# A change to a kernel

A Trainium2 kernel in raw Bass. Each change is traced through the code before it is run; then its result is given, and at the end why.

## The kernel

This version passes the check below. Parts that the changes do not touch are left out, as marked.

~~~python
import concourse.bass as bass
from concourse import mybir
from contextlib import ExitStack
F32 = mybir.dt.float32
F16 = mybir.dt.float16
I32 = mybir.dt.int32
U32 = mybir.dt.uint32
ALU = mybir.AluOpType
ACT = mybir.ActivationFunctionType
AX_X = mybir.AxisListType.X
# ... lines 11 to 16 stand in the diff
    B, _, S = ctxT.shape
    KD = D // P
    TT = S // P
    TILES = TOKENS // P
    H = 16
    DH = D // H
    G = 4
    NG = H // G
    VW = DH + 1
    KS_ROWS = 3 * DH
    SLOTS = NG * TT
    _, NE = gate.shape
    HID = w0.shape[2]
    KH = HID // P
    REGION = TOKENS
    NT = (2 * TOKENS + NE * (P - 1)) // P
    SPARE = (NE - 1) * REGION + NT * P
    SCORE_SCALE = 1.0 / (float(DH) ** 0.5 * WSCALE * WSCALE)
    with ExitStack() as ctx:
        def sb(name, shape, dt):
            return ctx.enter_context(nc.sbuf_tensor(name, shape, dt))
        def psum(name, shape, dt=F32):
            return ctx.enter_context(nc.psum_tensor(name, shape, dt))
        def sem(name):
            return ctx.enter_context(nc.semaphore(name))
        ident = sb("ident", [P, P], F32)
        WE = sb("WE", [P, NE, 6, KD * HID], F16)
        last_expert = WE[:, NE - 1, :, :].rearrange("p a n -> p (a n)")
        X = sb("X", [P, TILES, D], F32)
        stage = sb("stage", [P, 4, KD, D], F32)
        wh = sb("wh", [P, 4, KD, D], F16)
        wl = sb("wl", [P, 4, KD, D], F16)
        bq_s = sb("bq_s", [P, 2, 2], F32)
        bv_b = sb("bv_b", [P, D], F32)
        bo_b = sb("bo_b", [P, D], F32)
# ... lines 52 to 54 left out
        st6 = sb("st6", [P, TILES, 6], F32)
        mv = sb("mv", [P, TILES, 2], F32)
        sd = sb("sd", [P, TILES], F32)
        nw = sb("nw", [P, 2, TILES], F32)
        rstd = sb("rstd", [P, TILES], F32)
        xn = sb("xn", [P, TT, D], F32)
        xth = sb("xth", [P, KD, S], F16)
        xtl = sb("xtl", [P, KD, S], F16)
        c32 = sb("c32", [P, KD, S], F32)
        cth = last_expert[:, 4096:5120].rearrange("p (k s) -> p k s", k=KD)
        ctl = last_expert[:, 5120:6144].rearrange("p (k s) -> p k s", k=KD)
# ... lines 66 to 80 stand in the diff
        earlier = sb("earlier", [P, P], F16)
        ones = sb("ones", [P, P], F16)
        iota_e = sb("iota_e", [P, NE], F32)
        iota_t = sb("iota_t", [1, NT], F32)
        entry = sb("entry", [P, TILES, 2, 2], I32)
        weight = entry[:, :, :, 1].bitcast(F32)
        lg = sb("lg", [P, TT, NE], F32)
        m8 = sb("m8", [P, TT, 8], F32)
        i8 = sb("i8", [P, TT, 8], U32)
        idf = sb("idf", [P, TT, 2], F32)
        pick = sb("pick", [P, 2, TILES, NE], F32)
        both = sb("both", [P, TT, NE], F16)
# ... lines 93 to 97 left out
        chosen = sb("chosen", [P, TT, NE], F32)
        slot = sb("slot", [P, 2, TILES], I32)
        cnt = sb("cnt", [P, NE], F32)
        cnt_i = sb("cnt_i", [P, 2, NE], I32)
        ntile = sb("ntile", [P, NE], F32)
# ... lines 103 to 114 stand in the diff
        ysb = Ef[:, 2560:3072].rearrange("p (b n) -> p b n", b=2)
# ... lines 116 to 121 stand in the diff
        rows_d = nc.dram_tensor("rows_by_token", (TOKENS + P, D), F32, kind="Internal").ap()
        slot_d = nc.dram_tensor("entry_by_slot", (SPARE, 2), I32, kind="Internal").ap()
        SC = psum("SC", [P, 2, 2, S])
        PV = psum("PV", [P, S])
        NB = 3
        WB = psum("WB", [P, NB, 512])
        HB = SC
        TX, TM, YB = WB[:, 0, :], WB[:, 1, :], (WB[:, 2, :], PV)
# ... lines 130 to 137 left out
        s_vone = sem("value_ones_set")
        s_wh = sem("weight_high_parts_made")
        s_wl = sem("weight_low_parts_made")
# ... lines 141 to 145 left out
        s_xn = sem("rows_normalised")
        s_xbo = sem("output_bias_added")
        s_fill = sem("work_bank_filled")
        s_free = sem("work_bank_emptied")
        s_dve = sem("vector_step_done")
        s_pool = sem("pool_step_done")
        s_stack = [sem(f"group{g}_stacked") for g in range(NG)]
# ... lines 153 to 158 stand in the diff
        s_gate = sem("router_weights_loaded")
        s_gsplit = sem("router_weights_split")
        s_slotno = sem("slot_numbers_made")
        s_const = sem("router_constants_made")
        s_zero = sem("token_table_cleared")
# ... lines 164 to 170 left out
        s_xn2 = sem("expert_input_normalised")
        s_share = sem("choices_weighed")
        s_slot = sem("slots_numbered")
        s_idput = sem("tokens_placed")
# ... lines 175 to 197 left out
        slot_units = {s: [] for s in range(-1, B * SLOTS + 12)}
        def place(s, *unit):
            slot_units[s].append(unit)
        for b in range(B):
            base = SLOTS * (b - 1)
            at = (lambda o: -1) if b == 0 else (lambda o: base + o)
            if b == 0:
                for c in range(2):
                    place(-1, "k", b, c)
            for k in range(KD):
                place(at(0 + k), "xt", b, k)
            for c in range(2):
                if b:
                    place(at(2 + c), "k", b, c)
                place(at(2 + c), "q", b, c)
            for h in range(2):
                place(at(4 + h), "v", b, h)
        early = {(0, 0): (-1, -1), (0, 1): (0, 2), (0, 2): (2, 5), (0, 3): (5, 8)}
        for b in range(B):
            for g in range(NG):
                home = SLOTS * b + 4 * g
                first, last = early.get((b, g), (home - 10, home - 7))
                for n in range(TT * G):
                    place(first + (last - first + 1) * n // (TT * G), "max", b, g, n // G, n % G)
                place(last, "mt", b, g)
                place(home + 5, "ot", b, g)
# ... lines 224 to 236 stand in the diff
            eng.wait_ge(s_free, number[unit] + 1)
        def part_slot(n):
            return 3 * n + 1
        def context_slot(b):
            return SLOTS * (b - 2) + 7
# ... lines 242 to 247 left out
        def _(sp):
            xr = x.rearrange("(t p) d -> p t d", p=P)
            sp.dma_start(X[:, 0:TT, :], xr[:, 0:TT, :]).then_inc(s_x0, 16)
# ... lines 251 to 256 left out
            sp.dma_start(X[:, TT:TILES, :], xr[:, TT:TILES, :]).then_inc(s_x, 16)
            for t, v in ((bv_b, bv), (bo_b, bo)):
                sp.dma_start(t[:, :], v.rearrange("(a n) -> a n", a=1).broadcast_to([P, D])).then_inc(s_small, 16)
            sp.dma_start(g32[:, :, :], gate.rearrange("(k p) n -> p k n", p=P)).then_inc(s_gate, 16)
            for n, v in enumerate((g_xattn, g_ffn)):
                sp.dma_start(gains[:, n:n + 1], v.rearrange("(a n) -> a n", a=1).broadcast_to([P, 1])).then_inc(s_small, 16)
            def stack(b, g):
                if b:
                    sp.wait_ge(s_score, 2 * (SLOTS * (b - 1) + TT * (g + 1)))
                if g == 0:
                    emptied(sp, "q", b, 1)
                for r in range(2):
                    i = 2 * g + r
                    for t, (dst, parts) in enumerate(((QS, (0, 0, 1)), (KS, (0, 1, 0)))):
                        for o, hl in enumerate(parts):
                            row = 64 * r + DH * o
                            sp.dma_start(dst[row:row + DH, 2 * g:2 * g + 2, :],
                                         nat[DH * i:DH * i + DH, t, hl, :, :]).then_inc(s_stack[g], 16)
# ... lines 275 to 280 left out
            def store_rows(b, g):
                sp.wait_ge(s_xn2, b + 1)
                sp.dma_start(rows_d[0:TOKENS, :].rearrange("(t p) d -> p t d", p=P)[:, TT * b:TT * (b + 1), :],
                             xn[:, :, :]).then_inc(s_rows, 16)
            def clear(b, g):
                sp.wait_ge(s_empty, 1)
                sp.wait_ge(s_const, 1)
                sp.dma_start(slot_d.rearrange("(p n) a -> p n a", p=P), empty).then_inc(s_zero, 16)
                sp.dma_start(rows_d[TOKENS:TOKENS + P, :], nil).then_inc(s_zero, 16)
                sp.dma_start(out[TOKENS:TOKENS + P, :], nil).then_inc(s_zero, 16)
            def store_base(b, g):
                emptied(sp, "wo", b, 1)
                sp.dma_start(out[0:TOKENS, :].rearrange("(t p) d -> p t d", p=P)[:, TT * b:TT * (b + 1), :],
# ... lines 294 to 301 stand in the diff
                    jobs.append((early.get((b, g), (0, home - 7))[1], 1, maxima, b, g))
            for _, _, job, b, g in sorted(jobs, key=lambda j: (j[0], j[1], j[3], j[4])):
                job(b, g)
            def load_entries(i, lane):
                at = sp.value_load(tile_s[0:1, bass.ds(i, 1)], min_val=0, max_val=SPARE - P)
                if since(i, NL):
                    sp.wait_ge(s_ids[lane], (i - lane) * (16 // NL))
                sp.dma_start(filled[:, bass.ds(i, 1), :], slot_d[bass.ds(at, P), :].rearrange(
                    "p (a c) -> p a c", a=1)).then_inc(s_ids[lane], 16)
            sp.wait_ge(s_idput, 16 * 2 * TILES)
# ... lines 312 to 314 left out
            whole = NT // NL * NL
# ... lines 316 to 318 left out
            for i in range(whole, NT):
                load_entries(i, i % NL)
            sp.wait_ge(s_base, 16 * B)
            sp.wait_ge(s_add, 16 * NT)
        @block.gpsimd
        def _(pool):
            steps = [0]
            def step(ins):
                steps[0] += 1
                ins.then_inc(s_pool, 1)
                pool.wait_ge(s_pool, steps[0])
            pool.dma_start(c32[:, :, :], ctxT[0].rearrange("(k p) s -> p k s", p=P)).then_inc(s_ctx, 16)
            step(nc.gpsimd.memset(ident[:, :], 0.0))
            nc.gpsimd.affine_select(out=ident[:, :], in_=ident[:, :], compare_op=ALU.not_equal, fill=1.0,
                                    base=0, pattern=[[-1, P]], channel_multiplier=1).then_inc(s_ident, 1)
            pool.wait_ge(s_ident, 1)
            nc.gpsimd.memset(KS[32:64, :, :], -MSCALE).then_inc(s_vone, 1)
# ... lines 336 to 343 stand in the diff
            def constants():
                step(nc.gpsimd.memset(ones[:, :], 1.0))
                step(nc.gpsimd.memset(earlier[:, :], 1.0))
                step(nc.gpsimd.affine_select(out=earlier[:, :], in_=earlier[:, :], compare_op=ALU.is_gt, fill=0.0,
# ... lines 348 to 350 left out
                step(nc.gpsimd.iota(iota_t[:, :], pattern=[[1, NT]], base=0, channel_multiplier=0,
# ... lines 352 to 354 left out
                nc.gpsimd.iota(entry[:, :, :, 0], pattern=[[P, TILES], [0, 2]], base=0,
                               channel_multiplier=1).then_inc(s_const, 1)
            def load_part(n):
                e, m = divmod(n, 3)
                src = (w0, w1, wo)[m][e]
                pool.dma_start(part_stage(n).rearrange("p (k n) -> p k n", n=src.shape[1]),
# ... lines 361 to 370 stand in the diff
                pool.wait_ge(s_wsplit, n + 1)
                load_part(n + 2)
            def low_context(b):
                pool.wait_ge(s_cth, b + 1)
                nc.gpsimd.tensor_tensor(ctl[:, :, :], c32[:, :, :], cth[:, :, :], ALU.subtract).then_inc(s_ctsplit, 1)
                if b + 1 < B:
                    pool.wait_ge(s_ctsplit, b + 1)
                    pool.dma_start(c32[:, :, :], ctxT[b + 1].rearrange("(k p) s -> p k s", p=P)).then_inc(s_ctx, 16)
            def output_bias(b):
                pool.wait_ge(s_xn, b + 1)
                if b == 0:
                    pool.wait_ge(s_bias, 1)
# ... lines 383 to 410 stand in the diff
                    pool.wait_ge(s_tx, i - 1)
                pool.indirect_dma_start(xg[:, i % 2, :], None, rows_d[:, :], bass.IndirectOffsetOnAxis(
                    filled[:, i, 0:1].bitcast(U32), 0)).then_inc(s_xg[i % 2], 16)
            def scatter(i):
# ... lines 415 to 417 left out
                pool.indirect_dma_start(out[:, :], bass.IndirectOffsetOnAxis(filled[:, i, 0:1].bitcast(U32), 0),
                                        ysb[:, i % 2, :], None, compute_op=ALU.add).then_inc(s_add, 16)
            pool.wait_ge(s_rows, 16 * B)
            pool.wait_ge(s_base, 16 * B)
            pool.wait_ge(s_pv, B * SLOTS)
            LAG = 6
            for i in range(NT + LAG):
                if i < NT:
# ... lines 426 to 429 left out
        def _(act):
            def copy_output(act, q):
# ... lines 432 to 434 left out
                nc.scalar.activation(OT[:, q % 2, :], PV[:, :], ACT.Copy).then_inc(s_ot, 1)
# ... lines 436 to 438 left out
            def choice_exp(b):
                act.wait_ge(s_gap, b + 1)
                nc.scalar.activation(egap[:, :], gap[:, :], ACT.Exp).then_inc(s_egap, 1)
            def high_context(b):
                act.wait_ge(s_ctx, 16 * (b + 1))
                if b:
                    emptied(act, "v", b - 1, 1)
                nc.scalar.activation(cth[:, :, :], c32[:, :, :], ACT.Copy).then_inc(s_cth, 1)
            def high_part(n):
# ... lines 448 to 453 stand in the diff
            nc.scalar.activation(wh[:, 0:2, :, :], stage[:, 0:2, :, :], ACT.Copy, scale=WSCALE).then_inc(s_wh, 1)
            high_context(0)
            for n, (lo, hi) in enumerate(((0, TT), (TT, TILES))):
                act.wait_ge(s_stats, n + 1)
                nc.scalar.activation(sd[:, lo:hi], nw[:, 0, lo:hi], ACT.Sqrt).then_inc(s_sqrt, 1)
                if n == 0:
                    act.wait_ge(s_w2, 16 * 2)
                    nc.scalar.activation(wh[:, 2:4, :, :], stage[:, 2:4, :, :], ACT.Copy, scale=WSCALE).then_inc(s_wh, 1)
# ... lines 462 to 464 left out
            act.wait_ge(s_zero, 16 * 3)
            parts = {part_slot(n): n for n in range(3 * (NE - 1))}
            contexts = {context_slot(b): b for b in range(2, B)}
            for n in range(2 * B * SLOTS):
# ... lines 469 to 486 stand in the diff
                act.wait_ge(s_we[(3 * NE - 3 + n) % 2], 16 * ((3 * NE - 3 + n) // 2 + 1))
                if n == 0:
                    emptied(act, "v", B - 1, 1)
                nc.scalar.activation(WE[:, NE - 1, 2 * n, :], part_stage(3 * NE - 3 + n), ACT.Copy,
                                     scale=WSCALE).then_inc(s_last_high, 1)
            second_norm(B - 1)
            choice_exp(B - 1)
            def hidden(i, par):
# ... lines 495 to 497 left out
                nc.scalar.activation(silu[:, par, :], HB[:, par, 0, :], ACT.Silu, scale=1.0 / WSCALE).then_inc(s_silu, 1)
            def output(i, par):
# ... lines 500 to 502 left out
                nc.scalar.activation(ysb[:, par, :], YB[par][:, 0:D], ACT.Copy,
                                     scale=filled[:, bass.ds(i, 1), 1].bitcast(F32)).then_inc(s_ysb, 1)
            def expert_step(i, par):
                if not (isinstance(i, int) and i >= NT):
# ... lines 507 to 511 left out
            with act.Fori(4, NT - 1, 2) as i:
                for o in range(2):
                    expert_step(i + o, o)
            for i in range(NT - 1, NT + 2):
                expert_step(i, i % 2)
        @block.vector
        def _(dve):
            steps = [0]
            def step(ins):
                steps[0] += 1
                ins.then_inc(s_dve, 1)
                dve.wait_ge(s_dve, steps[0])
            def stats(lo, hi, ready):
                for t in range(lo, hi):
                    last = nc.vector.bn_stats(st6[:, t, :], X[:, t, :])
                step(last)
                for t in range(lo, hi):
                    last = nc.vector.bn_aggr(mv[:, t, :], st6[:, t, :])
                step(last)
                nc.vector.tensor_scalar(nw[:, 0, lo:hi], mv[:, lo:hi, 1], EPS, None, ALU.add).then_inc(ready, 1)
            def inverse_deviation(lo, hi, s_root, n):
                dve.wait_ge(s_root, n)
                v, a, r = nw[:, 0, lo:hi], nw[:, 1, lo:hi], rstd[:, lo:hi]
                step(nc.vector.reciprocal(r, sd[:, lo:hi]))
                step(nc.vector.tensor_tensor(a, r, r, ALU.mult))
# ... lines 537 to 543 stand in the diff
                else:
                    if b:
                        dve.wait_ge(s_fill, number["xt", b - 1, 1] + 1)
                    stored = b - 2
                if stored > 0:
# ... lines 549 to 556 stand in the diff
                return WB[:, n % NB, :]
            def split(high, low, src):
                step(nc.vector.tensor_copy(high, src))
                return nc.vector.tensor_tensor(low, src, high, ALU.subtract)
            def low_weights(n):
                dve.wait_ge(s_wh, n + 1)
                two = slice(2 * n, 2 * n + 2)
                nc.vector.scalar_tensor_tensor(out=wl[:, two, :, :].rearrange("p a k n -> p (a k n)"),
                                               in0=stage[:, two, :, :].rearrange("p a k n -> p (a k n)"), scalar=WSCALE,
                                               in1=wh[:, two, :, :].rearrange("p a k n -> p (a k n)"),
                                               op0=ALU.mult, op1=ALU.subtract).then_inc(s_wl, 1)
            def last_low(n):
                dve.wait_ge(s_last_high, n + 1)
# ... lines 570 to 575 stand in the diff
                    dve.wait_ge(s_slot, b)
                first = nc.vector.tensor_scalar(lg[:, :, :].rearrange("p t e -> p (t e)"), src[:, 0:TT * NE],
                                                1.0 / WSCALE, None, ALU.mult)
                step(first)
                for t in range(TT):
                    last = nc.vector.max(m8[:, t, :], lg[:, t, :])
                step(last)
                nc.vector.tensor_tensor(gap[:, :], m8[:, :, 1], m8[:, :, 0], ALU.subtract).then_inc(s_gap, 1)
# ... lines 584 to 587 left out
                for k in range(2):
                    last = nc.vector.tensor_tensor(
                        pick[:, k, TT * b:TT * (b + 1), :], iota_e[:, :].rearrange("p (a e) -> p a e", a=1).broadcast_to([P, TT, NE]),
                        idf[:, :, k:k + 1].broadcast_to([P, TT, NE]), ALU.is_equal)
                step(last)
                return nc.vector.tensor_tensor(both[:, :, :], pick[:, 0, TT * b:TT * (b + 1), :],
                                               pick[:, 1, TT * b:TT * (b + 1), :], ALU.add)
            def weigh_choices(b):
                dve.wait_ge(s_egap, b + 1)
                step(nc.vector.tensor_scalar(den[:, :], egap[:, :], 1.0, None, ALU.add))
                step(nc.vector.reciprocal(den[:, :], den[:, :]))
                step(nc.vector.tensor_scalar(weight[:, TT * b:TT * (b + 1), 0], den[:, :], tg[:, 1:2],
                                             1.0 / (WSCALE * WSCALE), ALU.mult, ALU.mult))
                nc.vector.tensor_tensor(weight[:, TT * b:TT * (b + 1), 1], weight[:, TT * b:TT * (b + 1), 0],
                                        egap[:, :], ALU.mult).then_inc(s_share, 1)
            def number_slots(b, src):
                ranks = src[:, 0:TT * NE].rearrange("p (t e) -> p t e", t=TT)
                step(nc.vector.tensor_tensor(slot_of[:, :, :], ranks, next_slot[:, :].rearrange(
                    "p (a e) -> p a e", a=1).broadcast_to([P, TT, NE]), ALU.add))
                for k in range(2):
                    step(nc.vector.tensor_tensor(chosen[:, :, :], slot_of[:, :, :],
                                                 pick[:, k, TT * b:TT * (b + 1), :], ALU.mult))
                    step(nc.vector.reduce_sum(slots_f[:, k, TT * b:TT * (b + 1)], chosen[:, :, :], AX_X))
                nc.vector.tensor_copy(slot[:, :, TT * b:TT * (b + 1)], slots_f[:, :, TT * b:TT * (b + 1)]).then_inc(s_slot, 1)
                dve.wait_ge(s_slot, b + 1)
                return nc.vector.tensor_tensor(next_slot[:, :], src[:, TT * NE:TT * NE + NE], next_slot[:, :], ALU.add)
            def list_tiles():
                emptied(dve, "rank", B - 1)
                one = slice(0, 1)
                step(nc.vector.scalar_tensor_tensor(out=cnt[:, :], in0=iota_e[:, :], scalar=-float(REGION),
                                                    in1=next_slot[:, :], op0=ALU.mult, op1=ALU.add))
                step(nc.vector.tensor_scalar(cnt_i[:, 0, :], cnt[:, :], float(P - 1), None, ALU.add))
# ... lines 620 to 624 left out
                while reach < NE:
                    a, z = cum[:, side, :], cum[:, 1 - side, :]
                    nc.vector.tensor_copy(z[:, 0:reach], a[:, 0:reach])
                    step(nc.vector.tensor_tensor(z[:, reach:NE], a[:, reach:NE], a[:, 0:NE - reach], ALU.add))
                    side, reach = 1 - side, 2 * reach
                wide = [1, NT, NE - 1]
                step(nc.vector.tensor_tensor(
                    before[:, 0, :, :], cum[one, side, 0:NE - 1].rearrange("p (a e) -> p a e", a=1).broadcast_to(wide),
                    iota_t[:, :].rearrange("p (t a) -> p t a", a=1).broadcast_to(wide), ALU.is_le))
                step(nc.vector.tensor_tensor(
                    before[:, 1, :, :], before[:, 0, :, :],
                    ntile[one, 0:NE - 1].rearrange("p (a e) -> p a e", a=1).broadcast_to(wide), ALU.mult))
                step(nc.vector.reduce_sum(tile_f[:, 0:2, :], before[:, :, :, :], AX_X))
                nc.vector.tensor_copy(tile_e[:, :], tile_f[:, 0, :])
                step(nc.vector.tensor_tensor(tile_f[:, 2, :], iota_t[:, :], tile_f[:, 1, :], ALU.subtract))
                step(nc.vector.tensor_scalar(tile_f[:, 2, :], tile_f[:, 2, :], float(P), None, ALU.mult))
                nc.vector.scalar_tensor_tensor(out=tile_s[:, :], in0=tile_f[:, 0, :], scalar=float(REGION),
                                               in1=tile_f[:, 2, :], op0=ALU.mult, op1=ALU.add).then_inc(s_tiles, 1)
            nc.vector.memset(PV[:, :], 0.0).then_inc(s_pz, 1)
# ... lines 644 to 646 left out
            step(nc.vector.tensor_scalar(bq_s[:, :, :], bq_s[:, :, :], WSCALE, None, ALU.mult))
            low_weights(0)
            inverse_deviation(0, TT, s_sqrt, 1)
            normalise(0, s_xn)
# ... lines 651 to 655 left out
            step(nc.vector.tensor_scalar(tg16[:, :], tg[:, :], 1.0 / WSCALE, None, ALU.mult))
            nc.vector.tensor_scalar(bo_b[:, :], bo_b[:, :], tg[:, 0:1], None, ALU.mult).then_inc(s_bias, 1)
            dve.wait_ge(s_gate, 16)
            step(nc.vector.tensor_scalar(gh[:, :, :], g32[:, :, :], WSCALE, None, ALU.mult))
            nc.vector.scalar_tensor_tensor(out=gl[:, :, :].rearrange("p k n -> p (k n)"),
# ... lines 661 to 671 stand in the diff
                    inverse_deviation(TT, TILES, s_sqrt, 2)
                if b == B - 1 and (kind, u[-1]) in (("at", 0), ("wo", 0), ("xt2", 0)):
# ... lines 674 to 682 stand in the diff
                    t, c = "qk".index(kind), u[2]
                    if b and t == 1 and c == 0:
                        for g in range(NG):
                            dve.wait_ge(s_stack[g], 16 * 12 * b)
                    high, low = nat[:, t, 0, c, :], nat[:, t, 1, c, :]
                    step(nc.vector.tensor_scalar(high, src, bq_s[:, t, c:c + 1], None, ALU.add))
                    last = nc.vector.scalar_tensor_tensor(out=low, in0=src, scalar=bq_s[:, t, c:c + 1], in1=high,
# ... lines 690 to 703 stand in the diff
                                                src, AX_X)
                elif kind == "mt":
                    g = u[2]
                    if b:
                        dve.wait_ge(s_mrow[g], 32 * b)
                    last = nc.vector.tensor_scalar(mrow[:, g, :], WB[0:G, n % NB, :], 1.0 / MSCALE, None, ALU.mult)
                elif kind == "ot":
                    g = u[2]
                    o = src.rearrange("p (t j w) -> p t j w", t=TT, j=G)
                    if b and g == 0:
                        dve.wait_ge(s_fill, number["at", b - 1, 1] + 1)
                    if b or g:
                        emptied(dve, "ot", b - (g == 0), (g - 1) % NG)
                    step(nc.vector.reciprocal(rec[:, :, :], o[:, :, :, DH]))
                    last = nc.vector.tensor_tensor(
                        att[:, :, G * DH * g:G * DH * (g + 1)].rearrange("p t (j d) -> p t j d", j=G),
                        o[:, :, :, 0:DH],
                        rec[:, :, :].rearrange("p t (j a) -> p t j a", a=1).broadcast_to([P, TT, G, DH]), ALU.mult)
                elif kind == "at":
                    last = split(ath[:, u[2], :], atl[:, u[2], :], src)
                elif kind == "wo":
                    if u[2] == 0:
                        dve.wait_ge(s_xbo, b + 1)
                    rows = X[:, TT * b + 2 * u[2]:TT * b + 2 * u[2] + 2, :].rearrange("p t d -> p (t d)")
                    last = nc.vector.scalar_tensor_tensor(out=rows, in0=src, scalar=tg16[:, 0:1], in1=rows,
                                                          op0=ALU.mult, op1=ALU.add)
                elif kind == "xt2":
                    last = split(ath[:, u[2], :], atl[:, u[2], :], src)
                elif kind == "gate":
                    last = choose(b, src, n)
                elif kind == "rank":
                    weigh_choices(b)
                    last = number_slots(b, src)
                last.then_inc(s_free, 1)
                if kind == "wo" and u[2] == 1:
                    dve.wait_ge(s_free, n + 1)
                    stats(TT * b, TT * (b + 1), s_stats2)
            list_tiles()
            def tile_split(i, par):
# ... lines 743 to 745 left out
                nc.vector.tensor_copy(xs[:, par, 0, :], TX[:, 0:D]).then_inc(s_xhigh, 1)
                dve.wait_ge(s_xhigh, i + 1)
                nc.vector.tensor_tensor(xs[:, par, 1, :], TX[:, 0:D], xs[:, par, 0, :], ALU.subtract).then_inc(s_xs, 1)
            def middle(i, par):
# ... lines 750 to 752 left out
                nc.vector.tensor_tensor(mid[:, par, :], HB[:, par, 1, :], silu[:, par, :], ALU.mult).then_inc(s_mid, 1)
            def middle_split(i, par):
# ... lines 755 to 759 left out
                nc.vector.tensor_tensor(ms[:, par, 1, :], TM, ms[:, par, 0, :], ALU.subtract).then_inc(s_ms, 1)
# ... lines 761 to 776 left out
        def _(pe):
# ... lines 778 to 782 left out
            def unit(u):
# ... lines 784 to 786 left out
                kind, b = u[0], u[1]
                if n >= NB:
                    pe.wait_ge(s_free, n - NB + 1)
                dst = WB[:, n % NB, :]
                if kind == "xt":
                    pe.wait_ge(s_xn, b + 1)
                    for t in range(TT):
                        last = nc.tensor.transpose(dst[:, P * t:P * (t + 1)], xn[:, t, P * u[2]:P * (u[2] + 1)], ident[:, :])
                elif kind in "qk":
# ... lines 796 to 800 left out
                    if b == 0:
                        pe.wait_ge(s_wh, 1)
                        pe.wait_ge(s_wl, 1)
# ... lines 804 to 807 left out
                elif kind == "v":
                    if b == 0:
                        pe.wait_ge(s_wh, 2)
                        pe.wait_ge(s_wl, 2)
# ... lines 812 to 816 left out
                elif kind == "max":
                    _, _, g, tt, j = u
# ... lines 819 to 821 left out
                    last = nc.tensor.matmul(dst, QS[64 * r:64 * r + KS_ROWS, pair, P * tt:P * (tt + 1)],
                                            KS[64 * r:64 * r + KS_ROWS, pair, :], start=True, stop=True)
                elif kind == "mt":
                    g = u[2]
                    emptied(pe, "max", b, g, TT - 1, G - 1)
                    for t in range(TT):
                        last = nc.tensor.transpose(dst[0:G, P * t:P * (t + 1)], mx[:, g % 2, t, :], ident[:, :])
                elif kind == "ot":
# ... lines 830 to 833 left out
                elif kind == "at":
# ... lines 835 to 837 left out
                elif kind == "wo":
                    emptied(pe, "at", b, 1)
                    for tt in range(2):
                        tok = slice(P * (2 * u[2] + tt), P * (2 * u[2] + tt + 1))
                        for k in range(KD):
                            last = three(dst[:, D * tt:D * (tt + 1)], ath[:, k, tok], atl[:, k, tok],
                                         wh[:, 3, k, :], wl[:, 3, k, :], k == 0, k == KD - 1)
                elif kind == "xt2":
                    pe.wait_ge(s_xn2, b + 1)
                    for t in range(TT):
                        last = nc.tensor.transpose(dst[:, P * t:P * (t + 1)], xn[:, t, P * u[2]:P * (u[2] + 1)], ident[:, :])
                elif kind == "gate":
                    emptied(pe, "xt2", b, 1)
                    if b == 0:
                        pe.wait_ge(s_gsplit, 1)
                    for t in range(TT):
                        for k in range(KD):
                            last = three(dst[:, NE * t:NE * (t + 1)], ath[:, k, P * t:P * (t + 1)],
                                         atl[:, k, P * t:P * (t + 1)], gh[:, k, :], gl[:, k, :], k == 0, k == KD - 1)
                elif kind == "rank":
                    emptied(pe, "gate", b)
# ... lines 859 to 865 left out
            def scores(n):
                s, pp = divmod(n, 2)
                b, s = divmod(s, SLOTS)
                g, st = divmod(s, TT)
                if (st, pp) == (0, 0):
                    pe.wait_ge(s_mrow[g], 32 * (b + 1))
                if n >= 2:
                    pe.wait_ge(s_exp, n - 1)
                for r in range(2):
                    rows = slice(64 * r, 64 * r + KS_ROWS + 1)
                    last = nc.tensor.matmul(SC[:, n % 2, r, :], KS[rows, 2 * g + pp, P * st:P * (st + 1)],
                                            QS[rows, 2 * g + pp, :], start=True, stop=True)
                last.then_inc(s_score, 1)
# ... lines 879 to 895 stand in the diff
            scores(0)
            scores(1)
            for s in range(B * SLOTS):
# ... lines 899 to 911 stand in the diff
            def turn_tile(i, par):
                pe.wait_ge(s_xg[par], i * 8 - 8 * par + 16)
                if since(i, 1):
                    pe.wait_ge(s_xs, i)
                for k in range(KD):
                    last = nc.tensor.transpose(TX[:, P * k:P * (k + 1)], xg[:, par, P * k:P * (k + 1)], ident[:, :])
                last.then_inc(s_tx, 1)
            def hidden(i, par, e):
# ... lines 920 to 922 left out
                for k in range(KD):
                    xh, xl = (xs[:, par, h, P * k:P * (k + 1)] for h in range(2))
                    for m in range(2):
                        high, low = (WE[:, bass.ds(e, 1), 2 * m + h, HID * k:HID * (k + 1)].rearrange(
                            "p a n -> p (a n)") for h in range(2))
                        last = three(HB[:, par, m, :], xh, xl, high, low, k == 0, k == KD - 1)
# ... lines 929 to 936 left out
            def output(i, par, e):
# ... lines 938 to 940 left out
                for k in range(KH):
                    mh, ml = (ms[:, par, h, P * k:P * (k + 1)] for h in range(2))
                    high, low = (WE[:, bass.ds(e, 1), 4 + h, D * k:D * (k + 1)].rearrange(
                        "p a n -> p (a n)") for h in range(2))
                    last = three(YB[par][:, 0:D], mh, ml, high, low, k == 0, k == KH - 1)
                last.then_inc(s_y, 1)
            def expert(i):
                return pe.value_load(tile_e[0:1, bass.ds(i, 1)], min_val=0, max_val=NE - 1)
# ... lines 949 to 951 left out
            def expert_step(i, par):
                if not (isinstance(i, int) and i >= NT):
                    hidden(i, par, expert(i))
                if not (isinstance(i, int) and i >= NT - 1):
                    turn_tile(i + 1, 1 - par)
                if since(i, 1) and not (isinstance(i, int) and i > NT):
# ... lines 958 to 963 left out
            with pe.Fori(4, NT - 1, 2) as i:
                for o in range(2):
                    expert_step(i + o, o)
            for i in range(NT - 1, NT + 2):
                expert_step(i, i % 2)
_NAMES = ["x", "ctxT", "g_xattn", "g_ffn", "wq", "bq", "wk", "bk", "wv", "bv", "woT", "bo", "gate", "w0", "w1", "wo"]
def kernel(x, ctx_1024, g_xattn, g_ffn, L0_xattn_Wq, L0_xattn_bq, L0_xattn_Wk, L0_xattn_bk, L0_xattn_Wv, L0_xattn_bv,
# ... lines 971 to 977 left out
    B, S, D = x.shape
    H, _, DH = L0_xattn_Wq.shape
# ... lines 980 to 1002 left out
~~~

## The check

Each version is built for the chip and then run in the instruction-level simulator with its race detector on. The run must end, and the outputs must be finite and agree with the reference within bounds. A version can fail by a data race, a semaphore race, a deadlock, NaN or inf, wrong values, a read of memory that it has not written, or a refusal by the build. The simulator fills memory that was never written with NaN and refuses most reads of bytes that still belong to an earlier tile.

## Change 1, to the kernel above

~~~diff
--- before.py
+++ after.py
@@ -11,6 +11,8 @@
 P = 128
 EPS = 1e-5
 WSCALE = 16.0
+EVEN_AT, ODD_AT = 0.5, 1.0
+EXP_BIAS = 8 * 0.6931471805599453
 MSCALE = 256.0
 def program(nc, x, ctxT, g_xattn, g_ffn, wq, bq, wk, bk, wv, bv, woT, bo, gate, w0, w1, wo, out):
     TOKENS, D = x.shape
@@ -66,15 +68,16 @@
         nat = sb("nat", [P, 2, 2, 2, S], F16)
         QS = last_expert[:, 0:4096].rearrange("p (h s) -> p h s", h=H // 2)
         KS = sb("KS", [P, H // 2, S], F16)
-        V = sb("V", [P, 2, TT, H, VW], F32)
+        V = sb("V", [P, 2, 2, TT, H, VW], F16)
+        v32 = xn[:, :, :].rearrange("p (h t) d -> p h (t d)", h=2)
         mx = sb("mx", [P, 2, TT, G], F32)
         mrow = sb("mrow", [G, NG, S], F16)
-        E = sb("E", [P, 4, 2, S], F32)
+        E = sb("E", [P, 2, 2, S], F32)
+        EP = sb("EP", [P, 4, 2, 2, S], F16)
         OT = sb("OT", [P, 2, S], F32)
         rec = sb("rec", [P, TT, G], F32)
         att = sb("att", [P, TT, D], F32)
-        ath = sb("ath", [P, KD, S], F16)
-        atl = sb("atl", [P, KD, S], F16)
+        ath, atl = xth, xtl
         g32 = sb("g32", [P, KD, NE], F32)
         gh = sb("gh", [P, KD, NE], F16)
         gl = sb("gl", [P, KD, NE], F16)
@@ -103,12 +106,11 @@
         cum = sb("cum", [P, 2, NE], F32)
         attf = att[:, :, :].rearrange("p t d -> p (t d)")
         before = attf[0:1, 0:2 * NT * (NE - 1)].rearrange("p (a t e) -> p a t e", a=2, t=NT)
-        tile_f = sb("tile_f", [1, 3, NT], F32)
+        tile_f = attf[0:1, 2 * NT * (NE - 1):2 * NT * (NE - 1) + 3 * NT].rearrange("p (a t) -> p a t", a=3)
         tile_e = sb("tile_e", [1, NT], I32)
         tile_s = sb("tile_s", [1, NT], I32)
         slots_f = sb("slots_f", [P, 2, TILES], F32)
-        filled = sb("filled", [P, NT, 2], I32)
-        Ef = E[:, :, :, :].rearrange("p a b n -> p (a b n)")
+        Ef = EP[:, :, :, :, :].rearrange("p a h b n -> p (a h b n)").bitcast(F32)
         xg = Ef[:, 0:512].rearrange("p (b d) -> p b d", b=2)
         silu = Ef[:, 512:1536].rearrange("p (b n) -> p b n", b=2)
         mid = Ef[:, 1536:2560].rearrange("p (b n) -> p b n", b=2)
@@ -116,6 +118,7 @@
         natf = nat[:, :, :, :, :].rearrange("p a b c n -> p (a b c n)")
         xs = natf[:, 0:1024].rearrange("p (b h n) -> p b h n", b=2, h=2)
         ms = natf[:, 1024:3072].rearrange("p (b h n) -> p b h n", b=2, h=2)
+        filled = Ef[:, 3072:3072 + 2 * NT].bitcast(I32).rearrange("p (t a) -> p t a", a=2)
         empty = Ef[:, 0:2 * (SPARE // P)].bitcast(I32).rearrange("p (n a) -> p n a", a=2)
         slot_no = Ef[:, 512:512 + SPARE // P].bitcast(I32)
         nil = Ef[:, 1024:1024 + D]
@@ -153,6 +156,8 @@
         s_mrow = [sem(f"group{g}_maxima_placed") for g in range(NG)]
         s_score = sem("scores_done")
         s_exp = sem("exponentials_done")
+        s_even = sem("even_heads_exponentials_split")
+        s_odd = sem("odd_heads_exponentials_split")
         s_pv = sem("values_weighted")
         s_ot = sem("attention_output_copied")
         s_pz = sem("output_bank_zeroed")
@@ -224,13 +229,13 @@
         for b in range(B):
             end = SLOTS * (b + 1)
             for c in range(2):
-                place(end + 2, "at", b, c)
+                place(end + 4, "at", b, c)
             for h in range(2):
-                place(end + 3, "wo", b, h)
+                place(end + 5, "wo", b, h)
             for k in range(KD):
-                place(end + 5, "xt2", b, k)
-            place(end + 6, "gate", b)
-            place(end + 8, "rank", b)
+                place(end + 7, "xt2", b, k)
+            place(end + 8, "gate", b)
+            place(end + 10, "rank", b)
         order = [u for s in sorted(slot_units) for u in slot_units[s]]
         number = {u: n for n, u in enumerate(order)}
         def emptied(eng, *unit):
@@ -294,8 +299,8 @@
                              X[:, TT * b:TT * (b + 1), :]).then_inc(s_base, 16)
             jobs = [(-2, 3, clear, 0, 0)]
             for b in range(B):
-                jobs.append((SLOTS * (b + 1) + 5, 2, store_rows, b, 0))
-                jobs.append((SLOTS * (b + 1) + 6, 3, store_base, b, 0))
+                jobs.append((SLOTS * (b + 1) + 7, 2, store_rows, b, 0))
+                jobs.append((SLOTS * (b + 1) + 8, 3, store_base, b, 0))
                 for g in range(NG):
                     home = SLOTS * b + 4 * g
                     jobs.append((home - 12 if b else -2, 0, stack, b, g))
@@ -336,8 +341,10 @@
             pool.wait_ge(s_vone, 1)
             nc.gpsimd.memset(KS[96:128, :, :], -MSCALE).then_inc(s_vone, 1)
             pool.wait_ge(s_vone, 2)
-            nc.gpsimd.memset(V[:, :, :, :, :], 1.0).then_inc(s_vone, 1)
+            nc.gpsimd.memset(V[:, :, 0, :, :, :], WSCALE).then_inc(s_vone, 1)
             pool.wait_ge(s_vone, 3)
+            nc.gpsimd.memset(V[:, :, 1, :, :, :], 0.0).then_inc(s_vone, 1)
+            pool.wait_ge(s_vone, 4)
             step(nc.gpsimd.memset(nil, 0.0))
             step(nc.gpsimd.memset(empty, 0))
             nc.gpsimd.iota(slot_no, pattern=[[1, SPARE // P]], base=0, channel_multiplier=SPARE // P).then_inc(s_slotno, 1)
@@ -361,10 +368,6 @@
                                src.rearrange("(k p) n -> p k n", p=P)).then_inc(s_we[n % 2], 16)
             def low_part(n):
                 e, m = divmod(n, 3)
-                if n == 0:
-                    pool.wait_ge(s_wl, 2)
-                    load_part(0)
-                    load_part(1)
                 pool.wait_ge(s_w16, n + 1)
                 nc.gpsimd.tensor_tensor(WE[:, e, 2 * m + 1, :], part_stage(n), WE[:, e, 2 * m, :],
                                         ALU.subtract).then_inc(s_wsplit, 1)
@@ -383,28 +386,38 @@
                 rows = X[:, TT * b:TT * (b + 1), :]
                 nc.gpsimd.tensor_tensor(rows, rows, bo_b[:, :].rearrange("p (a d) -> p a d", a=1).broadcast_to([P, TT, D]),
                                         ALU.add).then_inc(s_xbo, 1)
-            def place_entries(b):
-                pool.wait_ge(s_slot, b + 1)
-                if b == 0:
+            def place_entries(t):
+                pool.wait_ge(s_slot, t // TT + 1)
+                if t == 0:
                     pool.wait_ge(s_zero, 16 * 3)
-                for t in range(TT * b, TT * (b + 1)):
-                    for k in range(2):
-                        pool.indirect_dma_start(slot_d[:, :], bass.IndirectOffsetOnAxis(slot[:, k, t:t + 1].bitcast(U32), 0),
-                                                entry[:, t, k, :], None).then_inc(s_idput, 16)
+                for k in range(2):
+                    pool.indirect_dma_start(slot_d[:, :], bass.IndirectOffsetOnAxis(slot[:, k, t:t + 1].bitcast(U32), 0),
+                                            entry[:, t, k, :], None).then_inc(s_idput, 16)
+            def split_odd(n):
+                pool.wait_ge(s_exp, n + 1)
+                nc.gpsimd.tensor_tensor(EP[:, n % 4, 1, 1, :], E[:, n % 2, 1, :], EP[:, n % 4, 0, 1, :],
+                                        ALU.subtract).then_inc(s_odd, 1)
             low_context(0)
             constants()
-            jobs = [(part_slot(n), 0, low_part, n) for n in range(3 * (NE - 1))]
+            pool.wait_ge(s_wl, 2)
+            load_part(0)
+            load_part(1)
+            jobs = [(part_slot(n) + 1, 0, low_part, n) for n in range(3 * (NE - 1))]
+            for n in range(2 * B * SLOTS):
+                jobs.append((n / 2, -1, split_odd, n))
             for b in range(B):
                 if b:
                     jobs.append((context_slot(b), 1, low_context, b))
                 jobs.append((SLOTS * (b - 1) + 3, 2, output_bias, b))
                 if b < B - 1:
-                    jobs.append((SLOTS * (b + 1) + 9, 3, place_entries, b))
+                    for t in range(TT):
+                        jobs.append((SLOTS * (b + 1) + 11 + t, 3, place_entries, TT * b + t))
             for _, _, job, arg in sorted(jobs, key=lambda j: j[0:2]):
                 job(arg)
             pool.wait_ge(s_last_low, 1)
             load_part(3 * NE - 1)
-            place_entries(B - 1)
+            for t in range(TILES - TT, TILES):
+                place_entries(t)
             def gather(i):
                 pool.wait_ge(s_ids[i % NL], 16 * (i // NL + 1))
                 if i >= 2:
@@ -448,6 +461,7 @@
                 e, m = divmod(n, 3)
                 act.wait_ge(s_we[n % 2], 16 * (n // 2 + 1))
                 nc.scalar.activation(WE[:, e, 2 * m, :], part_stage(n), ACT.Copy, scale=WSCALE).then_inc(s_whigh, 1)
+            def scaled_part(n):
                 act.wait_ge(s_whigh, n + 1)
                 nc.scalar.activation(part_stage(n), part_stage(n), ACT.Copy, scale=WSCALE).then_inc(s_w16, 1)
             act.wait_ge(s_w, 16 * 2)
@@ -469,18 +483,25 @@
                 act.wait_ge(s_score, n + 1)
                 if n >= 4:
                     act.wait_ge(s_pv, (n - 4) // 2 + 1)
-                nc.scalar.activation(E[:, n % 4, :, :], SC[:, n % 2, :, :], ACT.Exp,
+                if n >= 2:
+                    act.wait_ge(s_even, n - 1)
+                    act.wait_ge(s_odd, n - 1)
+                nc.scalar.activation(E[:, n % 2, :, :], SC[:, n % 2, :, :], ACT.Exp, bias=EXP_BIAS,
+                                     scale=SCORE_SCALE)
+                nc.scalar.activation(EP[:, n % 4, 0, :, :], SC[:, n % 2, :, :], ACT.Exp, bias=EXP_BIAS,
                                      scale=SCORE_SCALE).then_inc(s_exp, 1)
                 s, half = divmod(n, 2)
-                if half == 1 and s % TT == 0 and s:
+                if half == 0 and s % TT == 1 and s > 1:
                     copy_output(act, s // TT - 1)
+                if half == 0 and s - 1 in parts:
+                    scaled_part(parts[s - 1])
                 if half == 1 and s in contexts:
                     high_context(contexts[s])
                 if half == 1 and s in parts:
                     high_part(parts[s])
-                if half == 1 and s >= SLOTS and s % SLOTS == 4:
+                if half == 1 and s >= SLOTS and s % SLOTS == 6:
                     second_norm(s // SLOTS - 1)
-                if half == 1 and s >= SLOTS and s % SLOTS == 7:
+                if half == 1 and s >= SLOTS and s % SLOTS == 9:
                     choice_exp(s // SLOTS - 1)
             copy_output(act, B * NG - 1)
             for n in range(3):
@@ -537,7 +558,9 @@
                 step(nc.vector.tensor_tensor(a, a, v, ALU.mult))
                 step(nc.vector.tensor_scalar(a, a, -0.5, 1.5, ALU.mult, ALU.add))
                 step(nc.vector.tensor_tensor(r, r, a, ALU.mult))
-            def normalise(b, ready):
+            def normalise(b, ready, n=0):
+                if n:
+                    dve.wait_ge(s_free, n)
                 if ready is s_xn2:
                     dve.wait_ge(s_fill, number["xt", min(b + 2, B - 1), 1] + 1)
                     stored = b
@@ -549,8 +572,8 @@
                     dve.wait_ge(s_fill, number["xt2", stored - 1, 1] + 1)
                     dve.wait_ge(s_rows, 16 * stored)
                 for t in range(TT):
-                    n = TT * b + t
-                    last = nc.vector.tensor_scalar(xn[:, t, :], X[:, n, :], mv[:, n, 0:1], rstd[:, n:n + 1],
+                    at = TT * b + t
+                    last = nc.vector.tensor_scalar(xn[:, t, :], X[:, at, :], mv[:, at, 0:1], rstd[:, at:at + 1],
                                                    ALU.subtract, ALU.mult)
                 last.then_inc(ready, 1)
             def bank(n):
@@ -570,6 +593,10 @@
                 nc.vector.scalar_tensor_tensor(out=WE[:, NE - 1, 2 * n + 1, :], in0=part_stage(3 * NE - 3 + n),
                                                scalar=WSCALE, in1=WE[:, NE - 1, 2 * n, :],
                                                op0=ALU.mult, op1=ALU.subtract).then_inc(s_last_low, 1)
+            def split_even(n):
+                dve.wait_ge(s_exp, n + 1)
+                nc.vector.tensor_tensor(EP[:, n % 4, 1, 0, :], E[:, n % 2, 0, :], EP[:, n % 4, 0, 0, :],
+                                        ALU.subtract).then_inc(s_even, 1)
             def choose(b, src, n):
                 if b:
                     dve.wait_ge(s_share, b)
@@ -661,11 +688,21 @@
                                            in0=g32[:, :, :].rearrange("p k n -> p (k n)"), scalar=WSCALE,
                                            in1=gh[:, :, :].rearrange("p k n -> p (k n)"),
                                            op0=ALU.mult, op1=ALU.subtract).then_inc(s_gsplit, 1)
+            step(nc.vector.tensor_scalar(bv_b[:, :], bv_b[:, :], WSCALE, None, ALU.mult))
             dve.wait_ge(s_const, 1)
+            exp_splits = {}
+            for s in range(B * SLOTS):
+                units = slot_units[s]
+                half = len(units) // 2
+                for m, k in ((2 * s, EVEN_AT * half), (2 * s + 1, half + ODD_AT * (len(units) - half))):
+                    n = len([u for q in slot_units for u in slot_units[q] if q < s]) + int(k)
+                    exp_splits.setdefault(n, []).append(m)
             for n, u in enumerate(order):
+                for m in exp_splits.get(n, []):
+                    split_even(m)
                 kind, b = u[0], u[1]
                 if kind == "xt" and u[2] == 0 and b:
-                    normalise(b, s_xn)
+                    normalise(b, s_xn, n)
                 if kind == "max" and u[2:] == (0, 0, 0) and b == 0:
                     dve.wait_ge(s_x, 16)
                     stats(TT, TILES, s_stats)
@@ -674,9 +711,11 @@
                     last_low(("at", "wo", "xt2").index(kind))
                 if kind == "xt2" and u[2] == 0:
                     inverse_deviation(TT * b, TT * (b + 1), s_sqrt2, b + 1)
-                    normalise(b, s_xn2)
+                    normalise(b, s_xn2, n)
                 dve.wait_ge(s_fill, n + 1)
                 src = bank(n)
+                if kind in ("xt", "at", "xt2") and n:
+                    dve.wait_ge(s_free, n)
                 if kind == "xt":
                     last = split(xth[:, u[2], :], xtl[:, u[2], :], src)
                 elif kind in "qk":
@@ -690,14 +729,15 @@
                                                           op0=ALU.add, op1=ALU.subtract)
                 elif kind == "v":
                     if b == 0:
-                        dve.wait_ge(s_vone, 3)
+                        dve.wait_ge(s_vone, 4)
                     if b >= 2 and u[2] == 0:
                         dve.wait_ge(s_pv, SLOTS * (b - 1))
-                    for tt in range(2):
-                        last = nc.vector.scalar_tensor_tensor(
-                            out=V[:, b % 2, 2 * u[2] + tt, :, 0:DH],
-                            in0=src[:, D * tt:D * (tt + 1)].rearrange("p (h d) -> p h d", h=H), scalar=1.0 / WSCALE,
-                            in1=bv_b[:, :].rearrange("p (h d) -> p h d", h=H), op0=ALU.mult, op1=ALU.add)
+                    step(nc.vector.tensor_tensor(v32[:, u[2], :].rearrange("p (t d) -> p t d", t=2),
+                                                 src.rearrange("p (t d) -> p t d", t=2),
+                                                 bv_b[:, :].rearrange("p (a d) -> p a d", a=1).broadcast_to([P, 2, D]), ALU.add))
+                    high, low = (V[:, b % 2, h, 2 * u[2]:2 * u[2] + 2, :, 0:DH].rearrange("p t h d -> p (t h) d")
+                                 for h in range(2))
+                    last = split(high, low, v32[:, u[2], :].rearrange("p (h d) -> p h d", d=DH))
                 elif kind == "max":
                     _, _, g, tt, j = u
                     last = nc.vector.reduce_max(mx[:, g % 2, tt, (j % 2) * 2 + j // 2:(j % 2) * 2 + j // 2 + 1],
@@ -879,17 +919,20 @@
             def weigh(s):
                 b, q = divmod(s, SLOTS)
                 g, st = divmod(q, TT)
-                pe.wait_ge(s_exp, 2 * s + 2)
+                pe.wait_ge(s_even, 2 * s + 2)
+                pe.wait_ge(s_odd, 2 * s + 2)
                 if st == 0 and s:
                     pe.wait_ge(s_ot, s // TT)
                 if st == 0 and g == 0:
                     emptied(pe, "v", b, 1)
-                for j in range(G):
-                    last = nc.tensor.matmul(PV[32 * j:32 * j + VW, :], V[:, b % 2, st, G * g + j, :],
-                                            E[:, (2 * s + j // 2) % 4, j % 2, :], start=(st == 0), stop=(st == TT - 1))
+                for hv, he in ((0, 0), (0, 1), (1, 0)):
+                    for j in range(G):
+                        last = nc.tensor.matmul(PV[32 * j:32 * j + VW, :], V[:, b % 2, hv, st, G * g + j, :],
+                                                EP[:, (2 * s + j // 2) % 4, he, j % 2, :],
+                                                start=(st == 0 and hv == he), stop=(st == TT - 1 and hv == 1))
                 last.then_inc(s_pv, 1)
             pe.wait_ge(s_ident, 1)
-            pe.wait_ge(s_vone, 3)
+            pe.wait_ge(s_vone, 4)
             pe.wait_ge(s_pz, 1)
             for u in slot_units[-1]:
                 unit(u)
@@ -899,13 +942,15 @@
                 units = slot_units[s]
                 for u in units[:len(units) // 2]:
                     unit(u)
+                if s:
+                    weigh(s - 1)
                 if s + 1 < B * SLOTS:
                     scores(2 * s + 2)
                 for u in units[len(units) // 2:]:
                     unit(u)
                 if s + 1 < B * SLOTS:
                     scores(2 * s + 3)
-                weigh(s)
+            weigh(B * SLOTS - 1)
             for s in range(B * SLOTS, B * SLOTS + 12):
                 for u in slot_units[s]:
                     unit(u)
~~~

### Trace

1. Hunks in order.
- Constants `EVEN_AT`, `ODD_AT`, `EXP_BIAS` = ln 256.
- V becomes two F16 halves; `v32` aliases `xn`; E shrinks to two F32 buffers; EP (four F16 high/low buffers) is new; `ath, atl = xth, xtl`.
- `tile_f` moves into att; `Ef` is now EP viewed as F32; `filled` moves into `Ef[3072:]`.
- Semaphores `s_even` and `s_odd`.
- `at`, `wo`, `xt2`, `gate`, `rank` and the two stores move two slots later.
- Pool: V memsets (`s_vone` up to 4), `load_part(0/1)` moved out, `place_entries` per tile, `split_odd`.
- ACT: `scaled_part` separated, two Exps per n, later copies.
- DVE: `s_free` waits, `split_even`, bv_b scaled, new V path.
- PE: `weigh` with three products, one step later.

2. Sizes. `cth = last_expert[:, 4096:5120]` with `k=KD`, and QS up to 4096 with H/2 = 8, give S = 512, TT = 4, KD = 2. Further D = 256, DH = 16, VW = 17, SLOTS = 16, and HID = 512 from 6144 = 6·1024. B and NE are not printed. With NE = 8 and B = 4, NT = (4096+1016)//128 = 39.

3. Does SBUF still hold it? V stays at 8704 bytes. E plus EP is 8192+16384 against 16384. Minus 4096 for ath/atl, and about 800 for `tile_f` and `filled`, growth is about 3.3 KB. For those sizes in bytes: ident through bo_b 133664; statistics 768; xn, xth, xtl, c32 12288; nat, KS, V 25088; mx, mrow 4224; E, EP 24576; OT, rec, att 8256. That is 208864. The printed router tensors add about 3490, giving 212352 against about 212,800. The omitted declarations (gains, tg, gap, `slot_of` and the like) look like some 350 bytes. It fits narrowly, though the total rests on inferred B and NE.

4. Are the aliases within bounds? EP is 8192 F16 = 4096 F32; `filled` ends at 3072+78. `tile_f` ends at 2·39·7+3·39 = 663 of att's 1024. Both fit.

5. Can `filled` land on EP while it is read? SP waits `s_idput, 16 * 2 * TILES`, which needs the last `place_entries`, hence `s_slot`, hence rank of B-1 on PE. PE runs `weigh(B * SLOTS - 1)` before slot 64. Matmuls complete in program order, as the Trainium skill's TensorE page states, so EP is free. The early `empty` and `nil` users end at `act.wait_ge(s_zero, 16 * 3)`, before the first Exp.

6. Does `v32` overwrite live xn? v of b stands in slot 16(b-1)+4, after xt of b; DVE waits `s_fill` of v, so the xt transposes have finished. Batch b-2's xt2 normalisation comes at +7 and waits `s_free, n`, so v's reads are over. Older stores were waited for by `dve.wait_ge(s_rows, 16 * stored)` in normalise(b). Closed.

7. xth shared with ath: q reads at +3, `at` of b-2 writes at +4 after its own fill, `wo` reads at +5, xt2 writes at +7, gate reads at +8, the next xt is at +16. PE order plus `s_fill` covers each WAR; the new `dve.wait_ge(s_free, n)` covers the same-engine write order. In slot 20, v of b=2 is appended before `at` of b=0.

8. Does `at` at +4 still precede `ot` of the next batch? `ot(b,0)` is at 16b+5 and waits on `number["at", b - 1, 1]`, in slot 16b+4. The margin is one slot, and it holds.

9. E and EP reuse. Exp n≥2 waits `s_even, n-1` and `s_odd, n-1`: splits through n-2, the last users of E[n%2]. For n = 4 and 5, `s_pv` ≥ 1, so weigh(0) has left EP[0] and EP[1]. The first Exp has no increment; the second, behind it in the strict FIFO, increments `s_exp`. Does that cover the first write? The Trainium skill gives ACT strict FIFO; the same-engine pipeline could only matter if completion overtook, which FIFO rules out. SC is freed by the same `s_exp`, after both reads.

10. PE trips. Iteration 0: scores(2) waits exp 0, scores(3) exp 1. Iteration 1: weigh(0) needs both splits at 2; scores(4) needs exp 2, which needs splits of 0. Iteration s: weigh(s-1) needs splits through 2s-1, whose scores were issued in iteration s-2. The DVE places `split_even(2s-1)` at the start of slot s, before the first-half units. Exp 2s needs weigh(s-2), in iteration s-1. No cycle. After the loop weigh(63) needs split 127, placed at the first unit of slot 64 or later; the unit `ot` in slot 65 exists, so index n is reached.

11. ACT copies. At s = 5, half 0, `copy_output(0)` follows exp 10; exp 10 needs weigh(3), done in iteration 4. weigh(4) in iteration 5 waits `s_ot` 1 and does not block exp 10. `ot` at slot 5 waits the same copy; scores(10) came in iteration 4. Group 14 copies at s = 61, group 15 after the loop. The waits inside `copy_output` are left out.

12. Pool order. low_part(n) has key 3n+2, after split_odd(6n+4), and waits `s_w16` from `scaled_part` after exp 6n+4, which needs splits through 6n+2. low_context(b) sits behind split_odd(2s) and waits for ACT after exp 2s+1, needing splits through 2s-1. place_entries at key 27 waits for rank in slot 26, needing no later odd split. The moved `wait_ge(s_wl, 2)` depends on DVE, ACT and DMA work that uses nothing later on pool.

13. second_norm at +6 follows `wo` at +5 and precedes xt2 at +7; choice_exp at +9 lies between gate (+8) and rank (+10). The stores at +7 and +8 match.

14. PSUM flags. `start=(st == 0 and hv == he)` is true only for (0,0); j selects separate 32-partition quadrants, so no clear reaches another group. The last product per quadrant carries stop.

15. Values. V high's ones column is 16 and low's is 0; `src + 16·bv` is 16v, so 16 cancels in the division, as does 256. Exp after maximum subtraction is at most about 256, well inside F16. Dropping low×low costs about 2^-22. `bv_b` was loaded under a `s_small` wait that is left out.

16. Operands. split_odd and split_even read and write SBUF only. The V view merges t and h with strides 272 and 17, which is regular. Exp takes `bias=EXP_BIAS`; the Trainium skill allows immediate scale and bias. How the builder takes a nonzero float bias, or a bitcast from F16 to F32, is not shown.

17. Weighing: no ordering fault was found. The riskiest new access is `v32` in xn, closed by `dve.wait_ge(s_free, n)` in normalise. The remaining risk is a build refusal, over space or the float bias. The forecast is a pass.

Verdict before the run: it passes the check (chance of passing: 69 in 100).

### Result

The version passed the check.

## Why change 1 passed

A near version deadlocked:

~~~text
DeadlockException: Deadlock detected!
simulate(): machine quiescent with 25 timeline(s) still parked — deadlock:
  core 0 I-123: parked on SemWait { wait: SyncWait { sync_type: semaphore, id: 119, ant_name: Some("work_bank_emptied"), wait_mode: sem_ge_imm, wait_value: Some(46), wait_reg: None }, receive_overhead_ns: 0 }
  core 0 I-1509: parked on SemWait { wait: SyncWait { sync_type: semaphore, id: 154, ant_name: Some("expert_weights_loaded0"), wait_mode: sem_ge_imm, wait_value: Some(16), wait_reg: None }, receive_overhead_ns: 8 }
[cut]
~~~

From that version to this one:

~~~diff
--- before.py
+++ after.py
@@ -369,8 +369,4 @@
             def low_part(n):
                 e, m = divmod(n, 3)
-                if n == 0:
-                    pool.wait_ge(s_wl, 2)
-                    load_part(0)
-                    load_part(1)
                 pool.wait_ge(s_w16, n + 1)
                 nc.gpsimd.tensor_tensor(WE[:, e, 2 * m + 1, :], part_stage(n), WE[:, e, 2 * m, :],
@@ -404,4 +400,7 @@
             low_context(0)
             constants()
+            pool.wait_ge(s_wl, 2)
+            load_part(0)
+            load_part(1)
             jobs = [(part_slot(n) + 1, 0, low_part, n) for n in range(3 * (NE - 1))]
             for n in range(2 * B * SLOTS):
~~~

The easiest place to break is the first expert-weight load. ACT runs `high_part(0)` at s = 1, half 1, right after Exp 3; it waits for `s_we[0]` to reach 16, which only `load_part(0)` supplies. Exp 4 comes later on ACT.

On Pool, `low_part(0)` has key `part_slot(0) + 1` = 2, and `split_odd(4)` has key 4/2 = 2 with priority -1, so it runs first. `split_odd(4)` waits for `s_exp` 5, that is, Exp 4.

In the near version `load_part(0)` stood inside `low_part(0)`, behind `split_odd(4)`. Exp 4 waited behind `high_part(0)`, which waited for the load, which waited for Exp 4. The message shows a wait for 16 on `expert_weights_loaded0` (I-1509), likely `high_part(0)`; the `work_bank_emptied` wait for 46 (I-123) is likely a consequence. The message names no cycle.

This version issues `load_part(0)` and `load_part(1)` before the job loop. Later loads, `load_part(n + 2)`, have slack: `low_part(0)` needs `scaled_part(0)`, after Exp 4, while `high_part(2)` comes after Exp 15. The kernel before the change had the loads inside `low_part(0)` too, but no `split_odd` job stood before it. The rule comes from the code: a load must not queue behind work that its own consumer gates.

The trace in hindsight. The forecast was right. Step 12 came nearest: its count of `low_part(n)` against `split_odd(6n+4)` and Exp 6n+4 is right. It followed only the moved `s_wl` wait, and never traced `load_part(0)` to the `s_we` wait in `high_part(0)`, where the near version hung.

Step 3 gives "ident through bo_b 133664"; the shapes alone sum to 133648. Step 12's sentence on `low_context(b)` holds only from b = 2: `context_slot(1)` is -9, so `low_context(1)` runs before every `split_odd`.

Step 3 also guessed "some 350 bytes" and rested on inferred B and NE. Step 12's view of the `s_wl` producers, step 11's waits inside `copy_output` and step 15's `s_small` wait rested on left-out lines. Step 9's "which FIFO rules out" is inference about completion.

The pass settles space, the float bias and the bitcast for the build; it settles nothing about the chip.

To carry over. When new per-step jobs that wait on an engine are sorted into another engine's queue, check each load already in that queue: none that the waited-on engine needs first may stand behind such a job.
